# A change to a kernel

A Trainium2 kernel in raw Bass. Each change is traced through the code before it is run; then its result is given, and at the end why.

## The inputs

From the reference program:

~~~python
kernel_name = 'mk_flamingo_gated_d1_seqx_r4_2de49d'
~~~

The reference program's inputs, by name, type and shape:

~~~text
x: float32 [2, 1024, 256]
ctx_768: float32 [2, 64, 192]
mask_1x1xSxS2_bk0: bool [1, 1, 1024, 64]
g_xattn: float32 [1]
g_ffn: float32 [1]
L0_xattn_ln_gamma: float32 [256]
L0_xattn_ln_beta: float32 [256]
L0_xattn_Wq: float32 [256, 1024]
L0_xattn_Wkv: float32 [192, 2048]
L0_xattn_Wo: float32 [1024, 256]
L0_xattn_bo: float32 [256]
L0_ffn_gate_w: float32 [16, 256]
L0_ffn_w1: float32 [16, 256, 512]
L0_ffn_w2: float32 [16, 512, 256]
~~~

## The kernel

This version passes the check below. Parts that the changes do not touch are left out, as marked.

~~~python
from contextlib import ExitStack
import concourse.bass as bass
from concourse import mybir
F32 = mybir.dt.float32
F32R = mybir.dt.float32r
BF16 = mybir.dt.bfloat16
F16 = mybir.dt.float16
U32 = mybir.dt.uint32
I32 = mybir.dt.int32
U8 = mybir.dt.uint8
ALU = mybir.AluOpType
ACT = mybir.ActivationFunctionType
AX = mybir.AxisListType
P = 128
BATCH, SEQ, DIM = 2, 1024, 256
TOKENS = BATCH * SEQ
TILES = TOKENS // P
LAST = TILES - 1
PER_BATCH = SEQ // P
DC = DIM // P
KEYS, CTX = 64, 192
HEADS, HDIM = 16, 64
INNER = HEADS * HDIM
HC = INNER // P
HK = HEADS * KEYS
HALF = HK // 2
EXPERTS, FF = 16, 512
FC = FF // P
CAPACITY = int(1.25 * TOKENS * 2 / EXPERTS)
SLOT_TILES = -(-CAPACITY // P)
SLOTS = [min(P, CAPACITY - P * j) for j in range(SLOT_TILES)]
ROW = DIM + 2
TOKEN, WEIGHT = DIM, DIM + 1
RING = 6
GATHERS = 5
DUMMY = SLOT_TILES * P
EPS = 1e-5
MASKED = 1e30
SCALE = HDIM ** -0.5
class Count:
    def __init__(self, engine, sem):
        self.engine, self.sem, self.k = engine, sem, 0
    def done(self, instruction):
        self.k += 1
        instruction.then_inc(self.sem, 1)
        self.engine.wait_ge(self.sem, self.k)
    def mark(self, instruction):
        self.k += 1
        instruction.then_inc(self.sem, 1)
    def sync(self):
        wait(self.engine, self.sem, self.k)
def exists(t, n=TILES):
    return 0 <= t < n
def wait(engine, sem, value):
    if value > 0:
        engine.wait_ge(sem, value)
def build(nc, x, ctx_in, mask, g_xattn, g_ffn, ln_gamma, ln_beta, wq, wkv, wo, bo, gate_w, w1, w2, out):
    padded = nc.dram_tensor("padded", [EXPERTS * TOKENS, ROW], F32, kind="Internal").ap()
# ... lines 59 to 64 left out
    with ExitStack() as held:
        def sb(name, shape, dt=F32):
            return held.enter_context(nc.sbuf_tensor(name, shape, dt))
        def pb(name, shape, dt=F32):
            return held.enter_context(nc.psum_tensor(name, shape, dt))
        def sem(name):
            return held.enter_context(nc.semaphore(name))
# ... lines 72 to 88 left out
        before = sb("before", [P, P], BF16)
# ... lines 90 to 153 left out
        slot_row = sb("slot_row", [P, 2, 2, 2], U32)
        w2_third = sb("w2_third", [P, 2 * FC, DIM], F32R)
        y_low = sb("y_low", [P - SLOTS[2], DIM])
        raw1 = sb("raw1", [P, 2, DC, FF])
        raw2 = wo_sb[:, :, :].rearrange("p (a c) d -> p a c d", a=2)
        xg = diag[:, 0:GATHERS * SLOT_TILES * ROW].rearrange("p (r k w) -> p r k w", r=GATHERS, k=SLOT_TILES)
        empty = sb("empty", [P, SLOT_TILES, ROW])
        h_first = wkv_a[:, 0:FC * CAPACITY].rearrange("p (c s) -> p c s", c=FC)
        y = wqT[:, 0:2 * SLOT_TILES].rearrange("p (a t) d -> p a t d", a=2)
        def w1_hl(p, k):
            return score_t[:, (4 * p + k) * 1024:(4 * p + k + 1) * 1024].rearrange("p (c f) -> p c f", c=DC)
        def w2_hl(p, k):
            if p == 2:
                return w2_third[:, FC * k:FC * (k + 1)]
            return score_t[:, (4 * p + 2 + k) * 1024:(4 * p + 3 + k) * 1024].rearrange("p (c d) -> p c d", c=FC)
        def h_both(p):
            n = 2 * FC * CAPACITY
            return value_t[:, p * n:(p + 1) * n].rearrange("p (c s) -> p c s", c=FC)
        def h_high_of(p):
            return h_both(p)[:, :, 0:CAPACITY]
        def h_low_of(p):
            return h_both(p)[:, :, CAPACITY + SLOTS[2]:]
        def h_third(p):
            return h_both(p)[:, :, 2 * P:2 * P + 2 * SLOTS[2]]
        def x_hl(p, k):
            n, at = DC * CAPACITY, 4 * FC * CAPACITY
            return value_t[:, at + (2 * p + k) * n:at + (2 * p + k + 1) * n].rearrange("p (c s) -> p c s", c=DC)
        ps_scores = pb("ps_scores", [P, 4, 512])
        ps_pT = pb("ps_pT", [P, 2, 512])
        ps_out = pb("ps_out", [P, 512])
        ps_misc = pb("ps_misc", [P, 512])
        ps_x1T = ps_scores[:, 3, 0:DIM]
        ps_zT = ps_misc[:, 0:DIM]
        def attn_of(t):
            return ps_misc[:, 0:DIM] if t == LAST else ps_out[:, 0:DIM]
        def pT_of(t, k):
            return pT_last[:, k] if t == LAST else pT[:, k]
        ps_logits = ps_scores[:, 2, 0:32].rearrange("p (a e) -> p a e", a=2)
        def count_bank(r):
            bank = ps_scores[:, 0, 0:32] if r >= LATE_PAIR else ps_scores[:, 2, 32:64]
            return bank.rearrange("p (a e) -> p a e", a=2)
        def h_at(t, h):
            if t == 0:
                return h_first[:, 2 * h:2 * h + 2]
            return ps_scores[:, 2 * h:2 * h + 2, 0:CAPACITY]
        def near_end(e):
            return e >= EXPERTS - 2
        def y_bank(e, k):
            n = SLOTS[k]
            if k == 2:
                return ps_misc[0:n, 0:DIM]
            if near_end(e):
                return ps_pT[0:n, k, 0:DIM] if e == EXPERTS - 2 else ps_scores[0:n, k, 0:DIM]
            return ps_out[0:n, k * DIM:(k + 1) * DIM]
        ld_ctx, ld_wv, ld_wo = (sem(f"ld_{n}") for n in ("ctx", "wv", "wo"))
        ld_wk = [sem(f"ld_wk{n}") for n in range(2)]
        ld_wq = [sem(f"ld_wq{n}") for n in range(2)]
        ld_x = [sem(f"ld_x{n}") for n in range(3)]
        ld_gate, ld_small, ld_mask = (sem(f"ld_{n}") for n in ("gate", "small", "mask"))
        consts, diag0, idle_ready = sem("consts"), sem("diag0"), sem("idle_ready")
        gate_centred, rows_sent = sem("gate_centred"), sem("rows_sent")
        filled, out_act, out_dve = sem("filled"), sem("out_act"), sem("out_dve")
        gates_ready, mask_ready = sem("gates_ready"), sem("mask_ready")
        stats1_ready, ln1_ready = sem("stats1_ready"), sem("ln1_ready")
        z1_ready, z1_turned, xn_ready, xn_split = sem("z1_ready"), sem("z1_turned"), sem("xn_ready"), sem("xn_split")
        scored, centred, low_ready, exped0, exped1 = (sem(n) for n in ("scored", "centred", "low_ready", "exped0", "exped1"))
        norm_ready, normed = sem("norm_ready"), sem("normed")
        turned, p_high, p_low, attended = sem("turned"), sem("p_high"), sem("p_low"), sem("attended")
        x1_ready, stats2_ready, ln2_ready = (sem(n) for n in ("x1_ready", "stats2_ready", "ln2_ready"))
        z2_ready, x1_turned, x1T_ready, logits, gated = (sem(n) for n in ("z2_ready", "x1_turned", "x1T_ready", "logits", "gated"))
        gated_read, shifted = sem("gated_read"), sem("shifted")
        x1_stored = [sem(f"x1_stored{k}") for k in range(2)]
        chosen_ready, counted, counts_read, slots_ready = (sem(n) for n in ("chosen_ready", "counted", "counts_read", "slots_ready"))
        spare_stored, empty_ready, empty_stored = sem("spare_stored"), sem("empty_ready"), sem("empty_stored")
        dispatched = [sem(f"dispatched{k}") for k in range(2)]
        dve_done, routing_done, pool_done = sem("dve_done"), sem("routing_done"), sem("pool_done")
        w1_loaded = [sem(f"w1_loaded{k}") for k in range(2)]
        w2_loaded = [sem(f"w2_loaded{k}") for k in range(2)]
        w1_high, w1_low, w2_high, w2_low = (sem(n) for n in ("w1_high", "w1_low", "w2_high", "w2_low"))
        fetched = [sem(f"fetched{k}") for k in range(GATHERS)]
        tailed = [sem(f"tailed{k}") for k in range(GATHERS)]
        added = [sem(f"added{k}") for k in range(2)]
        xg_turned, x_high, x_low = sem("xg_turned"), sem("x_high"), sem("x_low")
        h_made, h_act, h_high, h_low = sem("h_made"), sem("h_act"), sem("h_high"), sem("h_low")
        y_made, y_ready, y_lowered, y_last = sem("y_made"), sem("y_ready"), sem("y_lowered"), sem("y_last")
        JOBS = [("ctx", 0)] + [("kr", n) for n in range(2)]
        JOBS += [("kt", 0), ("gate", 0), ("kt", 1)] + [("q", n) for n in range(HC // 2)]
        JOBS += [("score", n) for n in range(4)] + [("vr", n) for n in range(2)]
        N_FIRST = len(JOBS)
        JOBS += [("score", n) for n in range(4, 6)] + [("vt", n) for n in range(2)] + [("score", n) for n in range(6, HC)]
        N_KEYS = len(JOBS)
        JOBS += [("value", n) for n in range(HC)]
        N_JOBS = len(JOBS)
        JOB_OF = {job: n for n, job in enumerate(JOBS)}
        BANKS = [ps_scores[:, n] for n in range(4)], [ps_pT[:, 0], ps_pT[:, 1], ps_out[:, :], ps_scores[:, 3]]
        JOBS_AFTER = {-2: range(N_FIRST, N_FIRST + 4), -1: range(N_FIRST + 4, N_KEYS + 4), 0: range(N_KEYS + 4, N_JOBS)}
        X_FIRST = 2
        NORMS = ((0, X_FIRST), (X_FIRST, TILES // 2), (TILES // 2, TILES - 4), (TILES - 4, TILES))
        def bank_of(n):
            return BANKS[0][n % 4] if n < N_KEYS else BANKS[1][(n - N_KEYS) % 4]
        SPLIT_W2 = {-2: (0, 1), -1: ()}
        PAIRS = TILES // 2
        LATE_PAIR = PAIRS - 3
        LATE_TILE = 2 * LATE_PAIR + 2
        CONSTS = 7
        block = held.enter_context(nc.Block())
        def steps(step, job=None, jobs_after=None, end=TILES):
            jobs_after = jobs_after or JOBS_AFTER
            for s in range(-2, end):
                step(s, s % 2, s // 2)
                if job:
                    for n in jobs_after.get(s, ()):
                        job(n, *JOBS[n])
        def dispatch_done(engine, r):
            engine.wait_ge(dispatched[r % 2], 64 * (r // 2 + 1))
        def expert_steps(step):
            for e in range(-4, EXPERTS):
                step(e, e % 2, e // 2)
        @block.sync
        def _(sp):
# ... lines 274 to 292 left out
            sp.dma_start(out[TOKENS:TOKENS + DUMMY, :].rearrange("(j p) d -> p j d", p=P),
                         zeros[:, None, :].to_broadcast([P, SLOT_TILES, DIM])).then_inc(spare_stored, 16)
            for e in range(2):
                sp.dma_start(raw1[:, e], w1_load[e]).then_inc(w1_loaded[e], 16)
# ... lines 297 to 301 left out
            def step(s, j, i):
                if s == 2:
                    sp.wait_ge(filled, N_JOBS)
                    for e in range(2):
                        sp.dma_start(raw2[:, e], w2_load[e]).then_inc(w2_loaded[e], 16)
                t, p = s - 3, (j + 1) % 2
                if exists(t):
                    sp.wait_ge(x1_ready, t + 1)
                    sp.dma_start(out[t * P:(t + 1) * P, :], x1[:, p]).then_inc(x1_stored[p], 16)
# ... lines 311 to 313 left out
            def fetch(e):
                if exists(e, EXPERTS):
                    n = e - GATHERS
                    if n >= 0:
                        sp.wait_ge(added[n % 2], SLOT_TILES * 16 * (n // 2 + 1))
                    at, r = e * TOKENS, e % GATHERS
                    sp.dma_start(xg[:, r, 0:2], padded[at:at + 2 * P, :].rearrange("(k p) r -> p k r", p=P)
                                 ).then_inc(fetched[r], 16)
                    if e > 0:
                        sp.dma_start(xg[0:SLOTS[2], r, 2], padded[at + 2 * P:at + CAPACITY, :]).then_inc(fetched[r], 16)
                    sp.dma_start(xg[SLOTS[2]:, r, 2, TOKEN:], padded[at + 2 * P:at + CAPACITY, TOKEN:]).then_inc(tailed[r], 16)
            for e in range(2):
                fetch(e)
            def expert(e, j, i):
                n = e + 3
                if 2 <= n < EXPERTS:
                    sp.wait_ge(w2_low, n - 1)
                    sp.dma_start(raw2[:, n % 2], w2_load[n]).then_inc(w2_loaded[n % 2], 16)
                n = e + 4
                if 2 <= n < EXPERTS:
                    sp.wait_ge(w1_low, n - 1)
                    sp.dma_start(raw1[:, n % 2], w1_load[n]).then_inc(w1_loaded[n % 2], 16)
                if e >= -1:
                    fetch(e + 3)
            expert_steps(expert)
        @block.gpsimd
        def _(pool):
# ... lines 341 to 366 left out
            def first_norms(a, b):
# ... lines 368 to 377 left out
                done.done(pool.tensor_tensor(la, ln_r[:, a:b], mean, ALU.mult))
                pool.tensor_scalar(ln_nb[:, a:b], la, -1.0, None, ALU.mult).then_inc(ln1_ready, 1)
            first_norms(0, X_FIRST)
            def mark_tokens(r):
                if r >= RING // 2:
                    dispatch_done(pool, r - RING // 2)
                at = 2 * r % RING
                done.done(pool.tensor_tensor(z2[:, at:at + 2, :, TOKEN].bitcast(I32), token[:, 2 * r:2 * r + 2, None].to_broadcast([P, 2, 2]),
                                             zeros[:, 0:4].bitcast(I32).rearrange("p (k q) -> p k q", k=2), ALU.add))
            def dispatch(r, k, choices=(0, 1)):
                pool.wait_ge(z2_ready, 2 * r + k + 1)
                for q in choices:
                    pool.indirect_dma_start(padded, bass.IndirectOffsetOnAxis(ap=slot_row[:, r % 2, k, q:q + 1], axis=0),
                                            z2[:, (2 * r + k) % RING, q], None).then_inc(dispatched[r % 2], 16)
            def second_norm(t):
                p = t % 2
                pool.wait_ge(stats2_ready, t + 1)
                if t >= LATE_TILE:
                    pool.tensor_tensor(l2[:, p, 1:2], l2[:, p, 0:1], power[:, 0:1], ALU.pow).then_inc(ln2_ready, 1)
                    return
                wait(pool, z2_ready, t - 1)
                done.done(pool.tensor_tensor(l2[:, p, 0:1], mv2[:, p, 1:2], eps_c[:, :], ALU.add))
                done.done(pool.tensor_tensor(l2[:, p, 1:2], l2[:, p, 0:1], power[:, 0:1], ALU.pow))
                pool.tensor_scalar(l2[:, p, 2:3], mv2[:, p, 0:1], l2[:, p, 1:2], -1.0, ALU.mult, ALU.mult).then_inc(ln2_ready, 1)
            def step(s, j, i):
                if s == 0:
                    first_norms(*NORMS[1])
                def split():
                    t, p = s + 1, (j + 1) % 2
                    if exists(t):
                        pool.wait_ge(xn_ready, t + 1)
                        wait(pool, scored, 2 * (t - 1))
                        done.done(pool.tensor_copy(xn[:, p, 0], xn_full[:, :, :]))
                        pool.tensor_tensor(xn[:, p, 1], xn_full[:, :, :], xn[:, p, 0].bitcast(F32),
                                           ALU.subtract).then_inc(xn_split, 1)
                def normalise():
                    t, p = s - 1, (j + 1) % 2
                    if exists(t):
                        pool.wait_ge(norm_ready, t + 1)
                        pool.tensor_tensor(probs[:, p], probs[:, p], norm[:, p, :, None].to_broadcast([P, HEADS, KEYS]),
                                           ALU.mult).then_inc(normed, 1)
                if 1 <= s <= 2:
                    normalise()
# ... lines 421 to 432 left out
                r = i - 3
                if exists(r, PAIRS) and s < LAST:
                    if j == 0:
                        mark_tokens(r)
# ... lines 437 to 439 left out
                        if r == 0:
                            pool.wait_ge(empty_stored, 16 * SLOT_TILES)
                    dispatch(r, j)
                    if s == LAST - 1:
# ... lines 444 to 450 left out
            pool.tensor_tensor(probs[:, p], probs[:, p], norm[:, p, :, None].to_broadcast([P, HEADS, KEYS]),
                               ALU.mult).then_inc(normed, 1)
            dispatch(PAIRS - 3, 1)
            mark_tokens(PAIRS - 2)
            mark_tokens(PAIRS - 1)
            pool.wait_ge(slots_ready, PAIRS - 1)
            dispatch(PAIRS - 2, 0, (0,))
            second_norm(LAST - 1)
            dispatch(PAIRS - 2, 0, (1,))
            dispatch(PAIRS - 2, 1, (0,))
            second_norm(LAST)
            dispatch(PAIRS - 2, 1, (1,))
            for k in range(2):
                pool.wait_ge(slots_ready, PAIRS + k)
                dispatch(PAIRS - 1, k)
            pool.memset(sent[:, :], 0.0).then_inc(rows_sent, 1)
            for k in range(2):
                pool.wait_ge(x1_stored[k], 16 * TILES // 2)
            pool.wait_ge(spare_stored, 16)
            for e in range(EXPERTS):
                j, i, r = e % 2, e // 2, e % GATHERS
                pool.wait_ge(fetched[r], 32 * (e // GATHERS + 1))
                pool.wait_ge(tailed[r], 16 * (e // GATHERS + 1))
                wait(pool, added[(j + 1) % 2], SLOT_TILES * 16 * (i + j))
                for k in range(SLOT_TILES):
                    if k == SLOT_TILES - 1:
                        pool.wait_ge(y_last, e + 1)
                    elif near_end(e) or k == 0:
                        pool.wait_ge(y_ready, 2 * e + k + 1 if near_end(e) else 2 * e + 2)
                    pool.indirect_dma_start(out, bass.IndirectOffsetOnAxis(ap=xg[0:SLOTS[k], r, k, TOKEN:TOKEN + 1].bitcast(U32), axis=0),
                                            y[0:SLOTS[k], j, k], None, compute_op=ALU.add).then_inc(added[j], 16)
            for k in range(2):
                pool.wait_ge(added[k], SLOT_TILES * 16 * EXPERTS // 2)
        @block.scalar
        def _(act):
            act.dma_start(gate_in[0:EXPERTS, :], gate_w).then_inc(ld_gate, 16)
            act.dma_start(gate_in[EXPERTS:EXPERTS + DC, 0:P], ln_gamma.rearrange("(c p) -> c p", p=P)).then_inc(ld_gate, 16)
            act.dma_start(gate_in[EXPERTS + DC:, 0:P], ln_beta.rearrange("(c p) -> c p", p=P)).then_inc(ld_gate, 16)
            def job(n, kind, a):
                act.wait_ge(filled, n + 1)
                bank = bank_of(n)
                if kind == "ctx":
                    op = act.activation(ctxT[:, 0], bank[:, 0:P], ACT.Copy)
                elif kind == "gate":
                    op = act.activation(small_t[:, 0:EXPERTS], bank[:, 0:EXPERTS], ACT.Copy)
                elif kind in ("kr", "vr"):
                    at = a * INNER // 2
                    op = act.activation(kv_rows[0:HDIM, 0 if kind == "kr" else 1, at:at + INNER // 2], bank[0:HDIM], ACT.Copy)
                elif kind in ("kt", "vt"):
                    if JOB_OF[("vt", 0)] == n:
                        act.wait_ge(ld_small, 16 * 3)
                        act.activation(tgates[:, :], gates[:, :], ACT.Tanh).then_inc(gates_ready, 1)
                    act.wait_ge(diag0, 1 if kind == "kt" else 2)
                    to = (k_diag if kind == "kt" else v_diag)[0:HDIM, 4 * a:4 * a + 4, :, 0:KEYS]
                    op = act.activation(to, bank[0:HDIM].rearrange("p (c b m) -> p c b m", c=4, b=BATCH), ACT.Copy,
                                        scale=-SCALE if kind == "kt" else 1.0)
                elif kind == "q":
                    op = act.activation(wqT[0:HDIM, 2 * a:2 * a + 2].rearrange("p c d -> p (c d)"), bank[0:HDIM], ACT.Copy)
                elif kind == "score":
                    c, q = a // (HC // 2), a % (HC // 2)
                    for b in range(BATCH):
                        op = act.activation(score_w[0][:, c, b, 2 * q * P:(2 * q + 2) * P].rearrange("p (c k) -> p c k", c=2),
                                            bank.rearrange("p (c b k) -> p c b k", c=2, b=BATCH)[:, :, b], ACT.Copy)
                else:
                    b, q = a // (HC // 2), a % (HC // 2)
                    op = act.activation(value_w[0][:, b, 2 * q:2 * q + 2].rearrange("p c d -> p (c d)"), bank, ACT.Copy)
                op.then_inc(out_act, 1)
            for n in range(N_FIRST):
                job(n, *JOBS[n])
            def copy_probs(t, halves=(0, 1)):
                for h in halves:
                    act.wait_ge(turned, 2 * t + h + 1)
                    if t == LAST:
                        act.wait_ge(scored, 2 * TILES)
                    elif h == 0:
                        wait(act, attended, t)
                    act.activation(pT_of(t, 0)[:, 4 * h:4 * h + 4].rearrange("p c n -> p (c n)"), ps_pT[:, h],
                                   ACT.Copy).then_inc(p_high, 1)
            def second_rows(t):
                p = t % 2
                act.wait_ge(ln2_ready, t + 1)
                bias = l2[:, p, 2:3]
                if t >= LATE_TILE:
                    bias = shift[:, p]
                    act.activation(bias, l2[:, p, 2:3], ACT.Copy, scale=l2[:, p, 1:2]).then_inc(shifted, 1)
                    act.wait_ge(shifted, t - LATE_TILE + 1)
                if t >= RING:
                    dispatch_done(act, (t - RING) // 2)
                act.activation(z2[:, t % RING, :, 0:DIM], x1[:, p, None, :].to_broadcast([P, 2, DIM]), ACT.Identity,
                               bias=bias, scale=l2[:, p, 1:2]).then_inc(z2_ready, 1)
            def copy_x1(t):
                act.wait_ge(x1_turned, t + 1)
                wait(act, logits, t)
                act.activation(x1T[:, :, :].rearrange("p c n -> p (c n)"), ps_x1T, ACT.Copy).then_inc(x1T_ready, 1)
            def gate_exp(t):
                p = t % 2
                act.wait_ge(ln2_ready, t + 1)
                act.wait_ge(logits, t + 1)
                wait(act, gated_read, t - 1)
                act.activation(gexp[:, p], ps_logits[:, p], ACT.Exp, scale=l2[:, p, 1:2]).then_inc(gated, 1)
            def probs_exp(t):
                j = t % 2
                act.wait_ge(centred, t + 1)
                act.activation(probs[:, j, 0:8], probs[:, j, 0:8], ACT.Exp, scale=-1.0).then_inc(exped0, 1)
                act.wait_ge(low_ready, t + 1)
                for n in range(8, HEADS):
                    at = (n - 8) * KEYS
                    op = act.activation(probs[:, j, n], ps_scores[:, 1, at:at + KEYS], ACT.Exp, scale=-1.0,
                                        bias=row_low[:, n:n + 1], accum_out=row_sum[:, j, n:n + 1])
                op.then_inc(exped1, 1)
            def step(s, j, i):
# ... lines 562 to 574 left out
                if exists(t):
# ... lines 576 to 579 left out
                    act.activation(z1[:, :], x_all[:, t], ACT.Identity,
                                   bias=ln_nb[:, t:t + 1], scale=ln_r[:, t:t + 1]).then_inc(z1_ready, 1)
                if exists(s - 3):
                    copy_x1(s - 3)
                if exists(s - 3) and s < LAST:
                    gate_exp(s - 3)
                if exists(s):
# ... lines 587 to 605 left out
            def rows_high(t, j):
                if exists(t, EXPERTS):
                    act.wait_ge(xg_turned, t + 1)
                    act.activation(x_hl(j, 0), ps_pT[:, :, 0:CAPACITY], ACT.Copy).then_inc(x_high, 1)
            def expert(e, j, i):
                if e == -1:
                    for k in range(2):
                        act.wait_ge(dispatched[k], 64 * PAIRS // 2)
                    act.dma_start(xg[0:SLOTS[2], 0, 2], padded[2 * P:CAPACITY, :]).then_inc(fetched[0], 16)
                    for t in range(2):
                        rows_high(t, t)
                t = e + 1
                if exists(t, EXPERTS):
                    for h in range(2):
                        act.wait_ge(h_made, 2 * t + h + 1)
                        act.activation(h_at(t, h), ps_scores[:, 2 * h:2 * h + 2, 0:CAPACITY], ACT.Gelu).then_inc(h_act, 1)
                if e >= 0:
                    rows_high(e + 2, j)
                t, p = e + 3, (j + 1) % 2
                if exists(t, EXPERTS):
                    act.wait_ge(w1_loaded[p], 16 * (t // 2 + 1))
                    wait(act, h_made, 2 * (t - 1))
                    if t < 2:
                        act.wait_ge(scored, 2 * TILES)
                    act.activation(w1_hl(p, 0), raw1[:, p], ACT.Copy).then_inc(w1_high, 1)
                for t in SPLIT_W2.get(e, (e + 2,)):
                    if exists(t, EXPERTS):
                        wait(act, y_made, SLOT_TILES * (t - 2))
                        act.wait_ge(w2_loaded[t % 2], 16 * (t // 2 + 1))
                        act.activation(w2_hl(t % 3, 0), raw2[:, t % 2], ACT.Copy).then_inc(w2_high, 1)
                if exists(e, EXPERTS):
                    wait(act, added[j], SLOT_TILES * 16 * i)
                    act.wait_ge(fetched[e % GATHERS], 32 * (e // GATHERS + 1))
                    act.wait_ge(tailed[e % GATHERS], 16 * (e // GATHERS + 1))
                    for k in range(SLOT_TILES):
                        act.wait_ge(y_made, SLOT_TILES * e + (2 if k == 0 and not near_end(e) else k + 1))
                        if k == SLOT_TILES - 1:
                            wait(act, y_last, e)
                            act.activation(y_low[:, :], ps_misc[SLOTS[k]:, 0:DIM], ACT.Copy,
                                           scale=xg[SLOTS[k]:, e % GATHERS, k, WEIGHT:WEIGHT + 1]).then_inc(y_lowered, 1)
                        else:
                            act.activation(y[0:SLOTS[k], j, k], y_bank(e, k), ACT.Copy,
                                           scale=xg[0:SLOTS[k], e % GATHERS, k, WEIGHT:WEIGHT + 1]).then_inc(y_ready, 1)
            expert_steps(expert)
        @block.vector
        def _(dve):
            done = Count(dve, dve_done)
            def job(n, kind, a):
                dve.wait_ge(filled, n + 1)
                bank = bank_of(n)
                if kind == "ctx":
                    dve.wait_ge(out_act, 1)
                    op = dve.tensor_copy(ctxT[0:CTX - P, 1], bank[0:CTX - P, P:2 * P])
                elif kind == "gate":
                    dve.wait_ge(out_act, n + 1)
                    op = dve.tensor_copy(small_t[:, EXPERTS:], bank[:, EXPERTS:DC * EXPERTS + 2 * DC])
                elif kind in ("kr", "vr"):
                    at = a * INNER // 2
                    op = dve.tensor_copy(kv_rows[HDIM:P, 0 if kind == "kr" else 1, at:at + INNER // 2], bank[HDIM:P])
                elif kind in ("kt", "vt"):
                    dve.wait_ge(diag0, 1 if kind == "kt" else 2)
                    to = (k_diag if kind == "kt" else v_diag)[HDIM:P, 4 * a:4 * a + 4, :, KEYS:P]
                    op = dve.tensor_scalar(to, bank[HDIM:P].rearrange("p (c b m) -> p c b m", c=4, b=BATCH),
                                           -SCALE if kind == "kt" else 1.0, None, ALU.mult)
                elif kind == "q":
                    op = dve.tensor_copy(wqT[HDIM:P, 2 * a:2 * a + 2].rearrange("p c d -> p (c d)"), bank[HDIM:P])
                elif kind == "score":
                    dve.wait_ge(out_act, n + 1)
                    c, q = a // (HC // 2), a % (HC // 2)
                    for b in range(BATCH):
                        hi, lo = (score_w[k][:, c, b, 2 * q * P:(2 * q + 2) * P].rearrange("p (c k) -> p c k", c=2) for k in range(2))
                        op = dve.tensor_tensor(lo, bank.rearrange("p (c b k) -> p c b k", c=2, b=BATCH)[:, :, b],
                                               hi.bitcast(F32), ALU.subtract)
                else:
                    dve.wait_ge(out_act, n + 1)
                    b, q = a // (HC // 2), a % (HC // 2)
# ... lines 682 to 684 left out
            def stats(a, b):
                for m in range(a, b):
                    done.mark(dve.bn_stats(stats1[:, m], x_all[:, m]))
                done.sync()
                for m in range(a, b):
                    dve.bn_aggr(mv1[:, m], stats1[:, m]).then_inc(stats1_ready, 1)
            def seen_keys():
                dve.wait_ge(ld_mask, 16)
                done.done(dve.tensor_scalar(mask_b[:, :, :], mask8[:, :, :], -1.0, -MASKED, ALU.add, ALU.mult))
                done.done(dve.tensor_reduce(seen[:, :], mask8[:, :, :], AX.X, ALU.max))
                done.done(dve.reciprocal(seen_r[:, :], seen[:, :]))
                dve.tensor_scalar(nan_row[:, :], seen_r[:, :], 0.0, None, ALU.mult).then_inc(mask_ready, 1)
            dve.memset(zeros[:, :], 0.0).then_inc(idle_ready, 1)
            job(0, *JOBS[0])
            dve.wait_ge(ld_gate, 48)
            done.done(dve.tensor_reduce(gate_mean[:, 0:1], gate_in[0:EXPERTS, :], AX.X, ALU.add))
            done.done(dve.tensor_scalar(gate_mean[:, 1:2], gate_mean[:, 0:1], 1.0 / DIM, None, ALU.mult))
            dve.tensor_scalar(gate_in[0:EXPERTS, :], gate_in[0:EXPERTS, :], gate_mean[:, 1:2], -1.0, ALU.subtract, ALU.mult
# ... lines 703 to 717 left out
            def counts_of(r):
                dve.wait_ge(counted, r + 1)
                for k in range(2):
                    op = dve.tensor_tensor(rsel[:, k], chosen[:, k],
                                           count_bank(r)[:, k, None, :].to_broadcast([P, 2, EXPERTS]), ALU.mult)
                op.then_inc(counts_read, 1)
            def second_stats(t):
                p = t % 2
                done.sync()
                dve.wait_ge(z2_ready, t - 1)
                done.done(dve.bn_aggr(mv2[:, p], stats2[:, :]))
                dve.tensor_scalar(l2[:, p, 2:3], mv2[:, p, 0:1], -1.0, None, ALU.mult)
                dve.tensor_scalar(l2[:, p, 0:1], mv2[:, p, 1:2], EPS, None, ALU.add).then_inc(stats2_ready, 1)
            def step(s, j, i):
                r = i - 2 if j == 1 else i - 3
# ... lines 733 to 735 left out
                def low(h):
                    if exists(s - 2):
                        dve.wait_ge(p_high, 2 * (s - 2) + h + 1)
                        dve.tensor_tensor(pT[:, 1, 4 * h:4 * h + 4].rearrange("p c n -> p (c n)"), ps_pT[:, h],
                                          pT[:, 0, 4 * h:4 * h + 4].rearrange("p c n -> p (c n)").bitcast(F32),
                                          ALU.subtract).then_inc(p_low, 1)
# ... lines 742 to 794 left out
                if exists(t1):
                    nan = nan_row[:, t1 % PER_BATCH:t1 % PER_BATCH + 1]
                    done.sync()
                    wait(dve, normed, t1 - 1)
                    dve.tensor_scalar(norm[:, p1], row_inv[:, :], nan, None, ALU.add).then_inc(norm_ready, 1)
                if s == 1:
                    for n in JOBS_AFTER[0]:
# ... lines 802 to 849 left out
            def low_probs(t, h):
                dve.wait_ge(p_high, 2 * t + h + 1)
                dve.tensor_tensor(pT_of(t, 1)[:, 4 * h:4 * h + 4].rearrange("p c n -> p (c n)"), ps_pT[:, h],
                                  pT_of(t, 0)[:, 4 * h:4 * h + 4].rearrange("p c n -> p (c n)").bitcast(F32),
                                  ALU.subtract).then_inc(p_low, 1)
            def first_residual(t):
                p = t % 2
                dve.wait_ge(attended, t + 1)
                dve.wait_ge(x1_stored[p], 16 * (t // 2))
                dve.wait_ge(z2_ready, t - 1)
                dve.scalar_tensor_tensor(x1[:, p], attn_of(t), tgates[:, 0:1], x_all[:, t], ALU.mult, ALU.add).then_inc(x1_ready, 1)
                dve.wait_ge(x1_ready, t + 1)
                done.mark(dve.bn_stats(stats2[:, :], x1[:, p]))
            def begin(r, a, b):
                dve.wait_ge(gated, 2 * r + b)
                link.done(dve.tensor_scalar(gden[:, a:b, :], gexp[:, a:b, :], 1.0, None, ALU.add))
                link.done(dve.reciprocal(prob0[:, a:b, :], gden[:, a:b, :]))
                dve.tensor_scalar(prob[:, a:b, :], prob0[:, a:b, :], -1.0, None, ALU.max).then_inc(gated_read, b - a)
                dve.wait_ge(gated_read, 2 * r + b)
                for k in range(a, b):
                    link.mark(dve.max(top[:, k], prob[:, k]))
            def find(a, b):
                link.sync()
                for k in range(a, b):
                    link.mark(dve.max_index(top_i[:, k], top[:, k], prob[:, k]))
            def choose(r, a, b):
                n = b - a
                link.done(dve.tensor_tensor(chosen[:, a:b, :, :], iota_f[:, None, None, :].to_broadcast([P, n, 2, EXPERTS]),
                                            top_i[:, a:b, 0:2, None].to_broadcast([P, n, 2, EXPERTS]), ALU.is_equal))
                with nc.allow_low_precision(reason="counts of 0, 1 and 2 are exact"):
                    dve.tensor_reduce(both[:, a:b, :], chosen[:, a:b, :, :].rearrange("p k q e -> p k e q"), AX.X, ALU.add
                                      ).then_inc(chosen_ready, 1)
                link.done(dve.scalar_tensor_tensor(den[:, a:b, :], top[:, a:b, 0:1], 1e-6, top[:, a:b, 1:2], ALU.add, ALU.add))
                link.done(dve.reciprocal(rden[:, a:b, :], den[:, a:b, :]))
                at = 2 * r % RING
                link.mark(dve.scalar_tensor_tensor(z2[:, at + a:at + b, :, WEIGHT], top[:, a:b, 0:2], tgates[:, 1:2],
                                                   rden[:, a:b, :].to_broadcast([P, n, 2]), ALU.mult, ALU.mult))
            def place(r, a, b, n):
                dve.wait_ge(counts_read, n)
                link.done(dve.tensor_reduce(rank[:, a:b, :], rsel[:, a:b, :, :], AX.X, ALU.add))
                dispatch_done(dve, r - 2)
                dve.scalar_tensor_tensor(slot_row[:, r % 2, a:b], top_i[:, a:b, 0:2], float(TOKENS), rank[:, a:b, :], ALU.mult, ALU.add
                                         ).then_inc(slots_ready, 1)
                for k in range(a, b):
                    link.done(dve.tensor_tensor(running[:, :], running[:, :], both[:, k], ALU.add))
            def counts_of_one(k):
                dve.wait_ge(counted, PAIRS + k)
                dve.tensor_tensor(rsel[:, k], chosen[:, k], count_bank(PAIRS - 1)[:, k, None, :].to_broadcast([P, 2, EXPERTS]), ALU.mult
                                  ).then_inc(counts_read, 1)
# ... lines 899 to 907 left out
            dve.wait_ge(normed, t - 1)
            dve.tensor_scalar(norm[:, p], row_inv[:, :], nan, None, ALU.add).then_inc(norm_ready, 1)
            low_probs(LAST - 1, 0)
            low_probs(LAST - 1, 1)
# ... lines 912 to 935 left out
            def rows_low(t, j):
                if exists(t, EXPERTS):
                    dve.wait_ge(x_high, t + 1)
                    dve.tensor_tensor(x_hl(j, 1), ps_pT[:, :, 0:CAPACITY], x_hl(j, 0).bitcast(F32), ALU.subtract).then_inc(x_low, 1)
            def expert(e, j, i):
                if e == -1:
# ... lines 942 to 944 left out
                if exists(t, EXPERTS):
                    for h in range(2):
                        fs, n = slice(2 * h, 2 * h + 2), 2 * P
                        dve.wait_ge(h_act, 2 * t + h + 1)
                        wait(dve, y_made, SLOT_TILES * (t - 1))
                        dve.tensor_copy(h_high_of(p)[:, fs], h_at(t, h)).then_inc(h_high, 1)
                        dve.wait_ge(h_high, 2 * t + h + 1)
                        dve.tensor_tensor(h_low_of(p)[:, fs], h_at(t, h)[:, :, 0:n], h_high_of(p)[:, fs, 0:n].bitcast(F32), ALU.subtract)
                        dve.tensor_tensor(h_third(p)[:, fs, SLOTS[2]:], h_at(t, h)[:, :, n:], h_high_of(p)[:, fs, n:].bitcast(F32),
                                          ALU.subtract).then_inc(h_low, 1)
                if e >= 0:
                    rows_low(e + 2, j)
                t, p = e + 3, (j + 1) % 2
                if exists(t, EXPERTS):
                    if t == 0:
                        dve.wait_ge(rows_sent, 1)
                    dve.wait_ge(w1_high, t + 1)
                    dve.tensor_tensor(w1_hl(p, 1), raw1[:, p], w1_hl(p, 0).bitcast(F32), ALU.subtract).then_inc(w1_low, 1)
                for t in SPLIT_W2.get(e, (e + 2,)):
                    if exists(t, EXPERTS):
                        dve.wait_ge(w2_high, t + 1)
                        dve.tensor_tensor(w2_hl(t % 3, 1), raw2[:, t % 2], w2_hl(t % 3, 0).bitcast(F32), ALU.subtract
                                          ).then_inc(w2_low, 1)
                if exists(e, EXPERTS):
                    n = SLOTS[2]
                    wait(dve, added[j], SLOT_TILES * 16 * i)
                    dve.wait_ge(fetched[e % GATHERS], 32 * (e // GATHERS + 1))
                    dve.wait_ge(tailed[e % GATHERS], 16 * (e // GATHERS + 1))
                    dve.wait_ge(y_lowered, e + 1)
                    dve.scalar_tensor_tensor(y[0:n, j, 2], y_bank(e, 2), xg[0:n, e % GATHERS, 2, WEIGHT:WEIGHT + 1], y_low[:, :], ALU.mult, ALU.add
                                             ).then_inc(y_last, 1)
            expert_steps(expert)
        @block.tensor
        def _(pe):
            def job(n, kind, a):
                bank = bank_of(n)
                wait(pe, out_act, n - 3)
                wait(pe, out_dve, n - 3)
                if kind == "ctx":
                    pe.wait_ge(consts, 1)
                    pe.wait_ge(ld_ctx, 16)
                    pe.transpose(bank[:, 0:P], ctx_sb[:, 0:P], ident[:, :])
                    op = pe.transpose(bank[0:CTX - P, P:2 * P], ctx_sb[:, P:CTX], ident[:, :])
                elif kind == "gate":
                    pe.wait_ge(gate_centred, 1)
                    rows = EXPERTS + 2 * DC
                    pe.transpose(bank[:, 0:rows], gate_in[:, 0:P], ident[0:rows, 0:rows])
                    op = pe.transpose(bank[:, rows:rows + EXPERTS], gate_in[0:EXPERTS, P:2 * P],
                                      ident[0:EXPERTS, 0:EXPERTS])
                elif kind in ("kr", "vr"):
                    if kind == "kr":
                        pe.wait_ge(ld_wk[a], 32)
                        pe.wait_ge(out_act, 1)
                        pe.wait_ge(out_dve, 1)
                    elif a == 0:
                        pe.wait_ge(ld_wv, 32)
                    at = (INNER if kind == "vr" else 0) + a * INNER // 2
                    pe.matmul(bank, ctxT[:, 0], wkv_a[:, at:at + INNER // 2], start=True, stop=False)
                    op = pe.matmul(bank, ctxT[0:CTX - P, 1], wkv_b[:, at:at + INNER // 2], start=False, stop=True)
                elif kind in ("kt", "vt"):
                    rows = "kr" if kind == "kt" else "vr"
                    pe.wait_ge(out_act, JOB_OF[(rows, a)] + 1)
                    pe.wait_ge(out_dve, JOB_OF[(rows, a)] + 1)
                    for q in range(4):
                        at = (4 * a + q) * P
                        op = pe.transpose(bank[:, q * P:(q + 1) * P], kv_rows[:, 0 if kind == "kt" else 1, at:at + P], ident[:, :])
                elif kind == "q":
                    if a % 2 == 0:
                        pe.wait_ge(ld_wq[a // 2], 16)
                    for q in range(2):
                        for c in range(DC):
                            at = (2 * a + q) * P
                            op = pe.transpose(bank[:, (q * DC + c) * P:(q * DC + c + 1) * P], wq_sb[:, c, at:at + P], ident[:, :])
                elif kind == "score":
                    c, q = a // (HC // 2), a % (HC // 2)
                    if c == 0:
                        pe.wait_ge(out_act, JOB_OF[("q", q)] + 1)
                        pe.wait_ge(out_dve, JOB_OF[("q", q)] + 1)
                    for k in range(2):
                        op = pe.matmul(bank[:, k * 2 * P:(k + 1) * 2 * P], wqT[:, 2 * q + k, c * P:(c + 1) * P],
                                       k_diag[:, 2 * q + k].rearrange("p b m -> p (b m)"), start=True, stop=True)
                else:
                    b, q = a // (HC // 2), a % (HC // 2)
                    if a == 0:
# ... lines 1029 to 1041 left out
            def keep_busy(n):
                for _ in range(n):
                    pe.matmul(ps_misc[:, :], idle_rows[:, 0:P], idle_rows, start=True, stop=True)
# ... lines 1045 to 1050 left out
            PARTS = ((0, 0), (1, 0), (0, 1))
            def batch_of(t):
                return t // PER_BATCH
# ... lines 1054 to 1086 left out
            def turn_x1(t):
                pe.wait_ge(x1_ready, t + 1)
                wait(pe, x1T_ready, t)
                for c in range(DC):
                    op = pe.transpose(ps_x1T[:, c * P:(c + 1) * P], x1[:, t % 2, c * P:(c + 1) * P], ident[:, :])
                op.then_inc(x1_turned, 1)
            def router(t):
                pe.wait_ge(x1T_ready, t + 1)
                wait(pe, gated, t)
                for c in range(DC):
                    op = pe.matmul(ps_logits[:, t % 2], x1T[:, c], gateT[c], start=c == 0, stop=c == DC - 1)
                op.then_inc(logits, 1)
# ... lines 1099 to 1125 left out
            def count_one(k):
                wait(pe, counts_read, PAIRS - 1 + k)
                pe.wait_ge(chosen_ready, PAIRS + k)
                to = count_bank(PAIRS - 1)
                pe.matmul(to[:, k], ones_b[:, :], running[:, :], start=True, stop=False)
                pe.matmul(to[:, k], before[:, :], both[:, k], start=False, stop=True).then_inc(counted, 1)
            def step(s, j, i):
                if exists(s - 2):
# ... lines 1134 to 1171 left out
            def turn(e, j, i):
                t = e + 2
                if exists(t, EXPERTS):
                    wait(pe, x_low, t)
                    pe.wait_ge(fetched[t % GATHERS], 32 * (t // GATHERS + 1))
                    for k in range(SLOT_TILES):
                        m = SLOTS[k]
                        for c in range(DC):
                            op = pe.transpose(ps_pT[:, c, k * P:k * P + m], xg[0:m, t % GATHERS, k, c * P:(c + 1) * P], ident[0:m, 0:m])
                    op.then_inc(xg_turned, 1)
            def first_product(e, j, i):
                t, p = e + 1, (j + 1) % 2
                if exists(t, EXPERTS):
                    pe.wait_ge(x_low, t + 1)
                    pe.wait_ge(w1_low, t + 1)
                    for f in range(FC):
                        if e == -1 and f == FC // 2:
                            turn(e, j, i)
                        if f % 2 == 0:
                            wait(pe, h_act if t == 1 else h_low, 2 * (t - 1) + f // 2 + 1)
                        for c in range(DC):
                            for a, b in PARTS:
                                op = pe.matmul(ps_scores[:, f, 0:CAPACITY], w1_hl(p, a)[:, c, f * P:(f + 1) * P],
                                               x_hl(p, b)[:, c], start=c == 0 and (a, b) == PARTS[0],
                                               stop=c == DC - 1 and (a, b) == PARTS[-1])
                        if f % 2 == 1:
                            op.then_inc(h_made, 1)
            def second_product(e, j, i):
                if exists(e, EXPERTS):
                    pe.wait_ge(w2_low, e + 1)
                    pe.wait_ge(h_low, 2 * e + 2)
                    for k in range(SLOT_TILES - 1):
                        if k == 0 and not near_end(e):
                            wait(pe, y_ready, 2 * e)
                        for f in range(FC):
                            for a, b in PARTS:
                                op = pe.matmul(y_bank(e, k), (h_low_of(j) if a else h_high_of(j))[:, f, k * P:(k + 1) * P], w2_hl(e % 3, b)[:, f],
                                               start=f == 0 and (a, b) == PARTS[0], stop=f == FC - 1 and (a, b) == PARTS[-1])
                        op.then_inc(y_made, 1)
                    wait(pe, y_last, e)
                    at = P * (SLOT_TILES - 1)
                    def third(f, low):
                        if low:
                            return pe.matmul(y_bank(e, 2), h_high_of(j)[:, f, at:], w2_hl(e % 3, 1)[:, f], start=False, stop=False)
                        return pe.matmul(ps_misc[:, 0:DIM], h_third(j)[:, f], w2_hl(e % 3, 0)[:, f], start=f == 0, stop=f == FC - 1)
                    for f in range(FC - 1):
                        third(f, False)
                        third(f, True)
                    third(FC - 1, True)
                    third(FC - 1, False).then_inc(y_made, 1)
            def expert(e, j, i):
                if e < 0:
                    if e == -2:
                        keep_busy(40)
                        turn(e, j, i)
                        keep_busy(8)
                    first_product(e, j, i)
                else:
                    first_product(e, j, i)
                    turn(e, j, i)
                    second_product(e, j, i)
            expert_steps(expert)
_INS = ['x', 'ctx_768', 'mask_1x1xSxS2_bk0', 'g_xattn', 'g_ffn', 'L0_xattn_ln_gamma', 'L0_xattn_ln_beta',
        'L0_xattn_Wq', 'L0_xattn_Wkv', 'L0_xattn_Wo', 'L0_xattn_bo', 'L0_ffn_gate_w', 'L0_ffn_w1', 'L0_ffn_w2']
def kernel(**inputs):
    import numpy as _np
    import concourse.bacc as _bacc
    from concourse import mybir as _mybir
    from concourse.bass_utils import run_bass_kernel_spmd as _run
    nc = _bacc.Bacc("TRN2", target_bir_lowering=False, num_devices=1)
    arrays, args = {}, []
    for name in _INS:
        a = _np.ascontiguousarray(inputs[name])
        arrays[f"in_{name}_dram"] = a
        args.append(nc.dram_tensor(f"in_{name}_dram", a.shape, _mybir.dt.from_np(a.dtype), kind="ExternalInput").ap())
    out = nc.dram_tensor("out_dram", (TOKENS + DUMMY, DIM), F32, kind="ExternalOutput").ap()
    build(nc, *args, out)
    r = _run(nc, [arrays], core_ids=[0])
    return r.results[0]["out_dram"][:TOKENS].reshape(BATCH, SEQ, DIM)
~~~

## The check

Each version is built for the chip and then run in the instruction-level simulator with its race detector on. The run must end, and the outputs must be finite and agree with the reference within bounds. A version can fail by a data race, a semaphore race, a deadlock, NaN or inf, wrong values, a read of memory that it has not written, or a refusal by the build. The simulator fills memory that was never written with NaN and refuses most reads of bytes that still belong to an earlier tile. The race detector takes semaphore waits and drains, with what follows from them, as order. Queue order serves between TensorE's matmuls and transposes, except in the row-tile case below; on another engine it does not order a compute instruction's write after an earlier compute instruction's read, whatever the distance. It also counts as data races, when nothing orders them, two engines on one PSUM bank and 32-partition quadrant, reads included; two matmuls from different row tiles of one tiling mode into one bank and quadrant; and two Pool instructions in which different Q7 cores both read or both write the same 16 partitions, the cores being counted from each operand's start partition. A wait on an engine's compute instruction covers its earlier compute instructions. Most reads of SBUF or PSUM bytes last written under another tensor's name are refused, padding included.

## Change 1, to the kernel above

~~~diff
--- before.py
+++ after.py
@@ -196,15 +196,10 @@
             if t == 0:
                 return h_first[:, 2 * h:2 * h + 2]
             return ps_scores[:, 2 * h:2 * h + 2, 0:CAPACITY]
-        def near_end(e):
-            return e >= EXPERTS - 2
-        def y_bank(e, k):
-            n = SLOTS[k]
-            if k == 2:
-                return ps_misc[0:n, 0:DIM]
-            if near_end(e):
-                return ps_pT[0:n, k, 0:DIM] if e == EXPERTS - 2 else ps_scores[0:n, k, 0:DIM]
-            return ps_out[0:n, k * DIM:(k + 1) * DIM]
+        def y_tile(e, k):
+            if e == EXPERTS - 1:
+                return ps_scores[:, k, 0:DIM]
+            return ps_misc[:, 0:DIM] if k == 1 else ps_out[:, k // 2 * DIM:(k // 2 + 1) * DIM]
         ld_ctx, ld_wv, ld_wo = (sem(f"ld_{n}") for n in ("ctx", "wv", "wo"))
         ld_wk = [sem(f"ld_wk{n}") for n in range(2)]
         ld_wq = [sem(f"ld_wq{n}") for n in range(2)]
@@ -475,8 +470,8 @@
                 for k in range(SLOT_TILES):
                     if k == SLOT_TILES - 1:
                         pool.wait_ge(y_last, e + 1)
-                    elif near_end(e) or k == 0:
-                        pool.wait_ge(y_ready, 2 * e + k + 1 if near_end(e) else 2 * e + 2)
+                    else:
+                        pool.wait_ge(y_ready, 2 * e + k + 1)
                     pool.indirect_dma_start(out, bass.IndirectOffsetOnAxis(ap=xg[0:SLOTS[k], r, k, TOKEN:TOKEN + 1].bitcast(U32), axis=0),
                                             y[0:SLOTS[k], j, k], None, compute_op=ALU.add).then_inc(added[j], 16)
             for k in range(2):
@@ -628,24 +623,27 @@
                     if t < 2:
                         act.wait_ge(scored, 2 * TILES)
                     act.activation(w1_hl(p, 0), raw1[:, p], ACT.Copy).then_inc(w1_high, 1)
+                def result(k):
+                    if exists(e, EXPERTS):
+                        act.wait_ge(y_made, SLOT_TILES * e + k + 1)
+                        act.activation(y[0:SLOTS[k], j, k], y_tile(e, k)[0:SLOTS[k]], ACT.Copy,
+                                       scale=xg[0:SLOTS[k], e % GATHERS, k, WEIGHT:WEIGHT + 1]).then_inc(y_ready, 1)
+                if exists(e, EXPERTS):
+                    wait(act, added[j], SLOT_TILES * 16 * i)
+                    act.wait_ge(fetched[e % GATHERS], 32 * (e // GATHERS + 1))
+                    act.wait_ge(tailed[e % GATHERS], 16 * (e // GATHERS + 1))
+                result(0)
                 for t in SPLIT_W2.get(e, (e + 2,)):
                     if exists(t, EXPERTS):
                         wait(act, y_made, SLOT_TILES * (t - 2))
                         act.wait_ge(w2_loaded[t % 2], 16 * (t // 2 + 1))
                         act.activation(w2_hl(t % 3, 0), raw2[:, t % 2], ACT.Copy).then_inc(w2_high, 1)
+                result(1)
                 if exists(e, EXPERTS):
-                    wait(act, added[j], SLOT_TILES * 16 * i)
-                    act.wait_ge(fetched[e % GATHERS], 32 * (e // GATHERS + 1))
-                    act.wait_ge(tailed[e % GATHERS], 16 * (e // GATHERS + 1))
-                    for k in range(SLOT_TILES):
-                        act.wait_ge(y_made, SLOT_TILES * e + (2 if k == 0 and not near_end(e) else k + 1))
-                        if k == SLOT_TILES - 1:
-                            wait(act, y_last, e)
-                            act.activation(y_low[:, :], ps_misc[SLOTS[k]:, 0:DIM], ACT.Copy,
-                                           scale=xg[SLOTS[k]:, e % GATHERS, k, WEIGHT:WEIGHT + 1]).then_inc(y_lowered, 1)
-                        else:
-                            act.activation(y[0:SLOTS[k], j, k], y_bank(e, k), ACT.Copy,
-                                           scale=xg[0:SLOTS[k], e % GATHERS, k, WEIGHT:WEIGHT + 1]).then_inc(y_ready, 1)
+                    act.wait_ge(y_made, SLOT_TILES * (e + 1))
+                    wait(act, y_last, e)
+                    act.activation(y_low[:, :], y_tile(e, 2)[SLOTS[2]:], ACT.Copy,
+                                   scale=xg[SLOTS[2]:, e % GATHERS, 2, WEIGHT:WEIGHT + 1]).then_inc(y_lowered, 1)
             expert_steps(expert)
         @block.vector
         def _(dve):
@@ -971,7 +969,7 @@
                     dve.wait_ge(fetched[e % GATHERS], 32 * (e // GATHERS + 1))
                     dve.wait_ge(tailed[e % GATHERS], 16 * (e // GATHERS + 1))
                     dve.wait_ge(y_lowered, e + 1)
-                    dve.scalar_tensor_tensor(y[0:n, j, 2], y_bank(e, 2), xg[0:n, e % GATHERS, 2, WEIGHT:WEIGHT + 1], y_low[:, :], ALU.mult, ALU.add
+                    dve.scalar_tensor_tensor(y[0:n, j, 2], y_tile(e, 2)[0:n], xg[0:n, e % GATHERS, 2, WEIGHT:WEIGHT + 1], y_low[:, :], ALU.mult, ALU.add
                                              ).then_inc(y_last, 1)
             expert_steps(expert)
         @block.tensor
@@ -1201,19 +1199,22 @@
                     pe.wait_ge(w2_low, e + 1)
                     pe.wait_ge(h_low, 2 * e + 2)
                     for k in range(SLOT_TILES - 1):
-                        if k == 0 and not near_end(e):
+                        if k == 0:
+                            wait(pe, y_last, e)
+                        else:
                             wait(pe, y_ready, 2 * e)
                         for f in range(FC):
                             for a, b in PARTS:
-                                op = pe.matmul(y_bank(e, k), (h_low_of(j) if a else h_high_of(j))[:, f, k * P:(k + 1) * P], w2_hl(e % 3, b)[:, f],
+                                op = pe.matmul(y_tile(e, k), (h_low_of(j) if a else h_high_of(j))[:, f, k * P:(k + 1) * P], w2_hl(e % 3, b)[:, f],
                                                start=f == 0 and (a, b) == PARTS[0], stop=f == FC - 1 and (a, b) == PARTS[-1])
                         op.then_inc(y_made, 1)
-                    wait(pe, y_last, e)
+                    if e < EXPERTS - 1:
+                        pe.wait_ge(y_ready, 2 * e + 1)
                     at = P * (SLOT_TILES - 1)
                     def third(f, low):
                         if low:
-                            return pe.matmul(y_bank(e, 2), h_high_of(j)[:, f, at:], w2_hl(e % 3, 1)[:, f], start=False, stop=False)
-                        return pe.matmul(ps_misc[:, 0:DIM], h_third(j)[:, f], w2_hl(e % 3, 0)[:, f], start=f == 0, stop=f == FC - 1)
+                            return pe.matmul(y_tile(e, 2)[0:SLOTS[2]], h_high_of(j)[:, f, at:], w2_hl(e % 3, 1)[:, f], start=False, stop=False)
+                        return pe.matmul(y_tile(e, 2), h_third(j)[:, f], w2_hl(e % 3, 0)[:, f], start=f == 0, stop=f == FC - 1)
                     for f in range(FC - 1):
                         third(f, False)
                         third(f, True)
~~~

### Trace

1. The hunks, in order. Constants: CAPACITY = int(1.25·2048·2/16) = 320, SLOT_TILES = 3, SLOTS = [128, 128, 64].
 - `near_end` and `y_bank` become `y_tile`. For e ≤ 14, k=0 is `ps_out` columns 0–255, k=1 is `ps_misc` columns 0–255, and k=2 is `ps_out` columns 256–511. For e = 15, tile k is `ps_scores` bank k.
 - Pool: the waits before the scatter of k=0 and k=1 become `y_ready` ≥ 2e+k+1.
 - ACT: `result(0)` moves ahead of the w2 copy and `result(1)` follows it; the lowering into `y_low` comes last. The `added`, `fetched` and `tailed` waits move ahead of `result(0)`.
 - DVE: the third tile is read through `y_tile(e, 2)[0:n]`.
 - PE: k=0 waits `y_last` ≥ e, k=1 waits `y_ready` ≥ 2e, and the third product waits `y_ready` ≥ 2e+1 when e < 15. The old `wait(pe, y_last, e)` before the third is removed.

2. Shapes of the new operands. `k // 2 * DIM` gives 0 for k=0 and 256 for k=2, so `ps_out[:, 256:512]` ends at the bank's edge. `y_tile(e, 2)[0:64]` and `[64:]` are slices of a two-dimensional view, the form `bank[0:HDIM]` already uses. The product `h_third(j)[:, f]` has 2·64 = 128 columns, so it fills all 128 partitions of `y_tile(e, 2)`. Outputs are fp32 and 256 wide within one bank. ACT reads partitions 64–127 and writes the 64 rows of `y_low`; DVE reads one PSUM tensor plus SBUF operands. The engines and memories are legal.

3. Bank `ps_out`, k=0 write. Can PE overwrite the previous expert's results? At e=1, readers of `ps_out` from e=0 are ACT `result(0)` (`y_ready` 1), ACT's `y_low` read (`y_lowered` 1) and DVE's read (`y_last` 1). PE does `wait(pe, y_last, 1)`. DVE raised that after `dve.wait_ge(y_lowered, 1)`, and ACT raised `y_lowered` after `result(0)`. The one wait covers all three. At e=7 the value is 7, which again comes from e=6.

4. Third product in the same bank as k=0. At e=0 ACT's `result(0)` reads `ps_out` columns 0–255 after `y_made` ≥ 1. PE's third product could otherwise collide with that read and, through `start=f == 0`, clear the bits of the whole bank. PE stops at `pe.wait_ge(y_ready, 1)`, which is the completion of exactly that read; at e=7 it is 15, the increment of `result(0)` for e=7 after 14 earlier ones. The PSUM page of the Trainium skill says a first matmul clears written bits over the bank and not data. The k=0 group has already stopped and been evacuated, so nothing open is lost.

5. Accumulation inside the third. `third(0, False)` has start=True over 128 partitions, so bits in all quadrants are set for columns 256–511. `third(0, True)` adds to partitions 0–63 with start=False. The order remains high, low for f=0..2, then low, high for f=3, with stop on the final high. The sums are unchanged.

6. Bank `ps_misc`, k=1. Its previous reader is `result(1)` of e-1, whose increment is number 2e. PE's `wait(pe, y_ready, 2 * e)` names that. At e=0 there is no wait: what wrote or read `ps_misc` before? `keep_busy(40)` and `keep_busy(8)` already write the whole bank on PE at e=-2, ahead of k=1 in queue order, which serves between these TensorE matmuls. Earlier readers, such as the attention of LAST, meet `keep_busy` first; moreover `first_product` at t=0 waits `x_low` ≥ 1, which DVE raises from `rows_low` after its residual reads. While ACT reads k=1, PE writes k=2 in the other bank. That pair is separate.

7. `ps_out` at e=0, k=0: old attention outputs were read there by DVE in `first_residual`, ahead of the DVE expert loop. PE waits `w2_low` ≥ 1 from that loop, so those reads are covered. The k=2 columns follow the same wait.

8. Last expert. At e=14, `first_product` fills `ps_scores` banks 0–3 for t=15. At e=15 PE writes banks 0, 1, 2. Could Gelu or the DVE split still be reading? `pe.wait_ge(h_low, 32)` is the last split of t=15, itself after `h_act` 32 on ACT. Both are finished. `first_product` (t=16) and `turn` (t=17) do nothing. The third skips its `y_ready` wait, since bank 2 differs from bank 0 and bank 1. ACT reads the three after `y_made` 46, 47 and 48.

9. Does ACT deadlock, now that `result(0)` stands before the w2 copy and PE waits for it mid-expert? At e=0, ACT needs `h_made` 4 (first_product t=1), `xg_turned` 3 (turn t=2), and w1 for t=3. PE issues the first two before `second_product`. The load n=3 on SP needs `w1_low` ≥ 2, which DVE gives at e=-2. Then `y_made` 1 needs `w2_low` 1 and `h_low` 2: w2 tile 0 is split at e=-2 and `h_low` 2 comes at e=-1. ACT runs `result(0)`, PE's third is released on its side, and ACT copies w2 for t=2.

10. Middle trip e=7. PE's k=0 needs `w2_low` 8 (DVE at e=5), `h_low` 16 (DVE at e=6) and `y_last` 7 (DVE at e=6). DVE at e=7 waits `w2_high` 10, which ACT gives after `result(0)`; none of PE's needs lies behind that DVE point. PE's `first_product` for t=8 needs `x_low` 9 (DVE e=6), `w1_low` 9 (DVE e=5) and `h_low` up to 16. The chain `result(0)`, w2, `result(1)`, `y_lowered`, `y_last` runs forward with no cycle.

11. The moved `added` wait: at e=7, `added[1]` ≥ 48·3 = 144 covers experts 1, 3, 5. Pool's scatter of 5 needs `y_last` 6, from DVE at e=5, which needs nothing from ACT past e=5. At e=15 the value is 336, for experts 1 to 13. This wait also protects `y[:, j]` before `result(0)`, and still precedes `result(1)`.

12. w2 buffers. The copy for t=e+2 overwrites the slot of e-1 and waits `y_made` ≥ 3e, all three tiles of e-1. `result(0)` ahead of it only makes that earlier. DVE's low write follows `w2_high`.

13. Pool. For k=0 it waits `y_ready` 2e+1, for k=1 2e+2, for k=2 `y_last` e+1. ACT alone raises `y_ready` and does so k=0 then k=1, so each value names one write. Accumulates of the preceding expert are still awaited through `added[(j + 1) % 2]`. The scatter of k=0 reads `y[.., 0]` while ACT writes `y[.., 1]`, which are disjoint. Fetches into `xg` still wait on `added`, behind every read of the WEIGHT column.

14. `y_low` reuse: `wait(act, y_last, e)` remains before the lowering, so DVE's read for e-1 is over. Some DVE lines at e=-1 (parts of step and others) are left out; the verdict does not lean on them.

15. Weighing. No fault is found. The riskiest new access is the third product sharing `ps_out` with the k=0 result, closed by `pe.wait_ge(y_ready, 2 * e + 1)`; the next is k=0 over the old third, closed by `wait(pe, y_last, e)`. The forecast is a pass.

Verdict before the run: it passes the check (chance of passing: 92 in 100).

### Result

The version passed the check. It also gave the right result on a Trainium2 chip.

## Why change 1 passed

A near version deadlocked:

~~~text
DeadlockException: Deadlock detected!
simulate(): machine quiescent with 22 timeline(s) still parked — deadlock:
  Core 0: ACT waits for SP, SP waits for DVE, DVE waits for ACT.
  Core 0: ACT is stuck at I-1550 (EventSemaphore, just before kernel.py:629): fetched0 (Sem172) is 32 and must be >= 48. SP I-147 (DMACopy, kernel.py:315) would add 16, but comes 7 instructions after I-136, where SP is stuck; 5 more instructions would add to it.
  C
~~~

From that version to this one:

~~~diff
--- before.py
+++ after.py
@@ -631,5 +631,6 @@
                 if exists(e, EXPERTS):
                     wait(act, added[j], SLOT_TILES * 16 * i)
-                    act.wait_ge(fetched[e % GATHERS], 48 * (e // GATHERS + 1))
+                    act.wait_ge(fetched[e % GATHERS], 32 * (e // GATHERS + 1))
+                    act.wait_ge(tailed[e % GATHERS], 16 * (e // GATHERS + 1))
                 result(0)
                 for t in SPLIT_W2.get(e, (e + 2,)):
~~~

The change moves ACT's `added`, `fetched` and `tailed` waits ahead of `result(0)`, hence ahead of the w2 copy, so a wrong count there stops everything behind it.

The counts fit. Expert 0's ring slot receives 16 from SP's two-tile load and 16 from ACT's own load at e == -1, so `fetched[0]` reaches 32. SP's tail load raises `tailed[0]` to 16. The waits ask for exactly 32 and 16.

The near version asked `fetched` for 48; the message shows 32. The missing 16 is on `tailed`. The next increments of `fetched[0]` come from fetch(5). SP, likely stuck on `w2_low` ≥ 3 at e = 1, cannot reach it: DVE waits for w2_high 3, which ACT raises only after the parked wait. The message's cycle matches. Fetch(5) also needs `added[0]` ≥ 48 from expert 0's scatter.

The new bank sharing holds as well. The third product enters `ps_out` only after `pe.wait_ge(y_ready, 2 * e + 1)`, and the next k=0 after `wait(pe, y_last, e)`, which DVE raises after both ACT reads of that bank. The rule on two engines in one bank and quadrant comes from the check and from the PSUM page of the Trainium skill.

The trace in hindsight. Steps 3, 4, 6 and 8 decide the bank order, and steps 9 to 11 the absence of a cycle. 

Step 9 lists what ACT needs before `result(0)` but leaves out the moved `fetched` and `tailed` counts, the place where the near version deadlocked; step 11 recounts only `added`. For expert 0 these are 32 and 16, for expert 5 they are 64 and 32.

Step 9's `h_low` 2 at e = -1 rests partly on left-out DVE lines, and step 6's order of `keep_busy` after LAST's attention partly on left-out lines. The simulator pass settles both for the check, and the chip run gave the right result.

To carry over. When waits on DMA semaphores move ahead of work that other engines need, recount for the first use of each ring slot what every increment adds and to which semaphore, including DMAs issued by another engine.
